# Early LayerNorm batches of x split into half-batch chunks: their loads, statistics schedule and semaphore counts

A Trainium2 kernel in raw Bass, reviewed for correctness before it was run.

## The reference

~~~python
import numpy as np
import jax
import jax.numpy as jnp
def _softmax(x, axis=-1):
    return jax.nn.softmax(x, axis=axis)
def _gelu(x):
    return jax.nn.gelu(x, approximate=True)
def _silu(x):
    return jax.nn.silu(x)
def _sigmoid(x):
    return jax.nn.sigmoid(x)
def _layernorm(x, axis=-1, eps=1e-05):
    m = jnp.mean(x, axis=axis, keepdims=True)
    v = jnp.var(x, axis=axis, keepdims=True)
    return (x - m) / jnp.sqrt(v + eps)
def _scatter_add(tgt, idx, src, axis=0):
    return tgt.at[idx].add(src)
def _segment_sum(src, seg, n):
    return jax.ops.segment_sum(src, seg, n)
kernel_name = 'mk_adj_preln_d1_adj_r2_4ea8b2'
def setup_inputs(seed: int=0):
    np.random.seed(seed)
    _w = jnp.asarray
    def _rec_inputs():
        import jax
        import jax.numpy as jnp
        _gk = jax.random.key(seed)
        x = -0.0002928 + 1 * jax.random.normal(jax.random.fold_in(_gk, 1), (8192, 128), jnp.float32)
        _w = (1.0 + jnp.arange(8192, dtype=jnp.float32)) ** (-0.5)
        _w = _w / _w.mean()
        _pij = jnp.clip(0.000488281 * _w[:, None] * _w[None, :], 0.0, 1.0)
        _a = jax.random.uniform(jax.random.fold_in(_gk, 2), (8192, 8192)) < _pij
        _a = jnp.logical_or(_a, jnp.eye(8192, dtype=bool))
        _af = _a.astype(jnp.float32)
        _af = _af * jax.random.uniform(jax.random.fold_in(_gk, 3), (8192, 8192), jnp.float32, 0.05, 1)
        adj = _af
        return (x, adj)
    x, adj = _rec_inputs()
    def _L0_gnn_setup():
        import jax, jax.numpy as jnp
        import numpy as np
        N, D_IN, D_OUT = (8192, 128, 128)
        key = jax.random.key(seed)
        k1, k2, k3, k4 = jax.random.split(key, 4)
        x = jax.random.normal(k1, (N, D_IN), dtype=jnp.float32)
        adj = jax.random.uniform(k2, (N, N), dtype=jnp.float32)
        W = jax.random.normal(k3, (D_IN, D_OUT), dtype=jnp.float32) / np.sqrt(D_IN)
        b = jax.random.normal(k4, (D_OUT,), dtype=jnp.float32) * 0.01
        return {'x': x, 'adj': adj, 'W': W, 'b': b}
    _L0_gnn_all = _L0_gnn_setup()
    _L0_gnn_in = {k: v for k, v in _L0_gnn_all.items() if k in ('W', 'b')}
    del _L0_gnn_all
    return {'x': x, 'adj': adj, 'L0_gnn_W': _L0_gnn_in['W'], 'L0_gnn_b': _L0_gnn_in['b']}
def reference(x, adj, L0_gnn_W, L0_gnn_b):
    import jax
    import jax.numpy as jnp
    def _L0_gnn_ref(x, adj, W, b):
        import jax, jax.numpy as jnp
        import numpy as np
        N, D_IN, D_OUT = (8192, 128, 128)
        support = jnp.matmul(x, W)
        out = jnp.matmul(adj, support) + b
        return jax.nn.relu(out)
    h = jnp.maximum(_layernorm(x, axis=-1), 0.0)
    x = x + _L0_gnn_ref(h, adj, L0_gnn_W, L0_gnn_b)
    return x
_drawn_inputs = setup_inputs
def setup_inputs(seed=0):
    import zlib
    import numpy as np
    out = dict(_drawn_inputs(seed))
    spreads = {}
    factors = {'L0_gnn_b': 8.0}
    for name, (base, spread) in spreads.items():
        noise = np.random.default_rng([zlib.crc32(name.encode()), seed]).standard_normal(out[name].shape)
        drawn = base * np.exp(spread * noise) if base else spread * noise
        out[name] = jnp.asarray(drawn.astype(out[name].dtype))
    for name, factor in factors.items():
        out[name] = (out[name] * factor).astype(out[name].dtype)
    return out
~~~

## The kernel before

This version passed the check below.

~~~python
import itertools
from contextlib import ExitStack
import concourse.bass as bass
from concourse import mybir
P = 128
BANK = 512
N = 8192
TILES = N // P
COL_BLOCKS = N // BANK
PSUM_BANKS = 8
WIDTHS = [6, 2, 6, 2]
DEPTHS = [1, 3, 1, 3]
FIRST_BLOCK = [0, 6, 8, 14]
FIRST_BANK = [0, 6, 0, 6]
STEPS = [-(-TILES // d) for d in DEPTHS]
FIRST_STEP = [sum(STEPS[:g]) for g in range(len(WIDTHS))]
ALL_STEPS = sum(STEPS)
LAST = ALL_STEPS - 1
RAW_SLOTS, HIGH_SLOTS, LOW_SLOTS = 4, 3, 2
WIDEST = max(w * d for w, d in zip(WIDTHS, DEPTHS)) * BANK
BATCHES = [(0, 1), (1, 4)] + [(t, t + 4) for t in range(4, TILES, 4)]
SUMMED_BY_DVE = 4
EARLY = 4
FOUR_PASS = 2
NARROW_UNTIL = 24
HALVED_SINGLY = range(4, 10)
LOW_AT_ONCE_UNTIL = 12
WARMING, WARM = 2, 448
X_SLOTS = 4
Z_SLOTS = 2
DRAIN_AT = [3, 6, 8, 11, 13, 16]
PROJECT_AFTER, FINISH_AFTER, STORE_AFTER = 1, 4, 9
OUT_SLOTS = 2
EPS = 1e-5
HALF = BANK // 2
ALU = mybir.AluOpType
ACT = mybir.ActivationFunctionType
AXIS = mybir.AxisListType
F32 = mybir.dt.float32
F32R = mybir.dt.float32r
def group_of(t):
    return max(g for g in range(len(WIDTHS)) if FIRST_STEP[g] <= t)
def depth_of(t):
    g = group_of(t)
    return min(DEPTHS[g], TILES - (t - FIRST_STEP[g]) * DEPTHS[g])
def split_of(t):
    g = group_of(t)
    if t == 0:
        return [1, 1, 2, 2]
    if g == 0:
        return [3, 3] if t < FOUR_PASS or t >= NARROW_UNTIL else [2, 2, 2]
    return [1] * WIDTHS[g] if t == LAST else [WIDTHS[g]]
def blocks_of(t, i):
    start = sum(split_of(t)[:i])
    return range(start, start + split_of(t)[i])
def columns_of(t, blocks):
    deep = depth_of(t) * BANK
    return slice(blocks[0] * deep, (blocks[-1] + 1) * deep)
HALVED_BEFORE = [0] * (FOUR_PASS + 1)
def parts_of(t):
    parts = [(i, blocks_of(t, i)) for i in range(len(split_of(t)))]
    if t in HALVED_SINGLY:
        i, blocks = parts.pop()
        parts += [(i, range(c, c + 1)) for c in blocks]
    return parts
def halved(t, i=None):
    while len(HALVED_BEFORE) <= t:
        HALVED_BEFORE.append(HALVED_BEFORE[-1] + len(parts_of(len(HALVED_BEFORE) - 1)))
    return HALVED_BEFORE[t] + (len(parts_of(t)) if i is None else i + 1)
def landed(t, i):
    return 16 * len([s for s in range(t % RAW_SLOTS, t + 1, RAW_SLOTS) if i < len(split_of(s))])
def load_step(j):
    late = 2 if j < 8 else 1
    return (j - 3) * 4 + late
def later_batch(t, behind):
    for j in range(SUMMED_BY_DVE, len(BATCHES)):
        if load_step(j) + behind == t:
            return j
    return None
def mean_at(t):
    return later_batch(t, 0)
def variance_at(t):
    return later_batch(t, 2)
def rectified_at(t):
    if t in (2, 5):
        return 2 if t == 2 else 3
    j = t // 4 + 2
    return j if t % 4 == 3 and SUMMED_BY_DVE <= j < len(BATCHES) else None
def squares_at(t):
    for behind in (1, 2):
        j = later_batch(t, behind)
        if j is not None:
            at = BATCHES[j][0] + (behind - 1) * 2
            return j, range(at, at + 2)
    return None
def x_slot(j):
    return max(j - 1, 0) % X_SLOTS
def drained_at(t, after):
    for g in range(len(WIDTHS) - 1):
        for c in range(WIDTHS[g]):
            if FIRST_STEP[g + 1] + DRAIN_AT[c] + after == t:
                return FIRST_BLOCK[g] + c
    return None
def bank_of(n):
    g = max(g for g in range(len(WIDTHS)) if FIRST_BLOCK[g] <= n)
    return FIRST_BANK[g] + n - FIRST_BLOCK[g]
def gnn_layer(nc, x_batches, x_blocks, adj_piece, W, b, out_blocks):
    with ExitStack() as ctx:
        def sb(name, shape, dt=F32):
            return ctx.enter_context(nc.sbuf_tensor(name, shape, dt))
        def sem(name):
            return ctx.enter_context(nc.semaphore(name))
        raw = sb("raw", [P, RAW_SLOTS, WIDEST])
        high = sb("high", [P, HIGH_SLOTS, WIDEST], F32R)
        low = sb("low", [P, LOW_SLOTS, WIDEST], F32R)
        h_high = sb("h_high", [P, TILES, P], F32R)
        h_low = sb("h_low", [P, TILES, P], F32R)
        x_sb = sb("x_sb", [P, X_SLOTS, BANK])
        z_sb = sb("z_sb", [P, Z_SLOTS, BANK])
        squares = sb("squares", [P, 4, P])
        neg_sum = sb("neg_sum", [P, TILES])
        neg_mean = sb("neg_mean", [P, TILES])
        sum_squares = sb("sum_squares", [P, TILES])
        var_eps = sb("var_eps", [P, TILES])
        minus_half = sb("minus_half", [P, TILES])
        rstd = sb("rstd", [P, TILES])
        unread = sb("unread", [P, 1])
        h_first = sb("h_first", [P, FOUR_PASS, P])
        stats = sb("stats", [P, BATCHES[SUMMED_BY_DVE - 1][1], 6])
        moments = sb("moments", [P, BATCHES[SUMMED_BY_DVE - 1][1], 2])
        W_sb = sb("W_sb", [P, P])
        W_high = sb("W_high", [P, P], F32R)
        W_low = sb("W_low", [P, P], F32R)
        bias = sb("bias", [P, 1])
        sum_high = sb("sum_high", [P, OUT_SLOTS, BANK], F32R)
        sum_low = sb("sum_low", [P, OUT_SLOTS, BANK], F32R)
        neg_bias = sb("neg_bias", [P, 1])
        last_sum = sb("last_sum", [P, BANK])
        warm = last_sum[:, 0:WARM]
        banks = ctx.enter_context(nc.psum_tensor("banks", [P, PSUM_BANKS, BANK], F32))
        raw_landed = [[sem(f"raw_landed{s}_{i}") for i in range(4 if s == 0 else 3)] for s in range(RAW_SLOTS)]
        x_landed = [sem(f"x_landed{s}") for s in range(X_SLOTS)]
        x_first_landed = sem("x_first_landed")
        res_landed = [sem(f"res_landed{s}") for s in range(X_SLOTS)]
        params_landed = sem("params_landed")
        constants_ready = sem("constants_ready")
        warm_ready = sem("warm_ready")
        stats_ready = sem("stats_ready")
        moments_ready = sem("moments_ready")
        centre_ready = sem("centre_ready")
        centred = sem("centred")
        h_first_ready = sem("h_first_ready")
        early_high = sem("early_high")
        early_low = sem("early_low")
        summed = sem("summed")
        mean_ready = sem("mean_ready")
        squared = sem("squared")
        var_ready = sem("var_ready")
        rstd_ready = sem("rstd_ready")
        z_ready = sem("z_ready")
        h_high_ready = sem("h_high_ready")
        h_low_ready = sem("h_low_ready")
        W_high_ready = sem("W_high_ready")
        W_low_ready = sem("W_low_ready")
        high_ready = sem("high_ready")
        low_ready = sem("low_ready")
        high_used = sem("high_used")
        products_done = sem("products_done")
        closing_products = sem("closing_products")
        sum_high_ready = sem("sum_high_ready")
        sum_low_ready = sem("sum_low_ready")
        projected = sem("projected")
        neg_bias_ready = sem("neg_bias_ready")
        x_biased = sem("x_biased")
        last_sum_ready = sem("last_sum_ready")
        last_projected = sem("last_projected")
        output_ready = sem("output_ready")
        stored = [sem(f"stored{s}") for s in range(X_SLOTS)]
        block = ctx.enter_context(nc.Block())
        def columns(t):
            g = group_of(t)
            return WIDTHS[g] * depth_of(t) * BANK
        def x_landed_count(j):
            return 16 * len([i for i in range(1, j + 1) if x_slot(i) == x_slot(j)])
        @block.sync
        def _(sp):
            def load_x(j):
                if j == 5:
                    sp.wait_ge(centred, EARLY)
                if j > 5:
                    sp.wait_ge(z_ready, BATCHES[j - X_SLOTS][1] - EARLY)
                sp.dma_start(x_sb[:, x_slot(j), :], x_batches[j]).then_inc(x_landed[x_slot(j)], 16)
            def load_piece(t, i):
                sp.dma_start(raw[:, t % RAW_SLOTS, columns_of(t, blocks_of(t, i))], adj_piece(t, i)) \
                  .then_inc(raw_landed[t % RAW_SLOTS][i], 16)
            def load_residual(n):
                if n < X_SLOTS:
                    sp.wait_ge(z_ready, TILES - EARLY)
                else:
                    sp.wait_ge(stored[n % X_SLOTS], 16 * (n // X_SLOTS))
                sp.dma_start(x_sb[:, n % X_SLOTS, :], x_blocks[n]).then_inc(res_landed[n % X_SLOTS], 16)
            def store(n):
                sp.wait_ge(output_ready, n + 1)
                sp.dma_start(out_blocks[n], x_sb[:, n % X_SLOTS, :]).then_inc(stored[n % X_SLOTS], 16)
            sp.dma_start(x_sb[:, 0, 0:P], x_batches[0]).then_inc(x_first_landed, 16)
            for i in (0, 2, 3):
                load_piece(0, i)
            for t in range(1, ALL_STEPS):
                if t == 2:
                    load_x(3)
                if RAW_SLOTS <= t < RAW_SLOTS + FOUR_PASS:
                    sp.wait_ge(products_done, t - RAW_SLOTS + 1)
                if t >= RAW_SLOTS + FOUR_PASS:
                    sp.wait_ge(low_ready, halved(t - RAW_SLOTS))
                for i in range(len(split_of(t))):
                    load_piece(t, i)
                if mean_at(t) is not None:
                    load_x(mean_at(t))
                if t == 30:
                    sp.dma_start(W_sb[:, :], W).then_inc(params_landed, 16)
                    sp.dma_start(bias[:, :], b).then_inc(params_landed, 16)
                n = drained_at(t, 0)
                if n is not None:
                    load_residual(n)
                n = drained_at(t, STORE_AFTER)
                if n is not None:
                    store(n)
            for n in range(FIRST_BLOCK[-1], COL_BLOCKS):
                load_residual(n)
            for t in range(ALL_STEPS, ALL_STEPS + STORE_AFTER):
                n = drained_at(t, STORE_AFTER)
                if n is not None:
                    store(n)
            for n in range(FIRST_BLOCK[-1], COL_BLOCKS - 1):
                store(n)
            n = COL_BLOCKS - 1
            sp.wait_ge(output_ready, n + 1)
            sp.dma_start(out_blocks[n][:, 0:HALF], x_sb[:, n % X_SLOTS, 0:HALF]).then_inc(stored[n % X_SLOTS], 16)
            for s in range(X_SLOTS):
                sp.wait_ge(stored[s], 16 * (COL_BLOCKS // X_SLOTS + (s == n % X_SLOTS)))
        @block.gpsimd
        def _(pool):
            nc.gpsimd.memset(minus_half[:, :], -0.5).then_inc(constants_ready, 1)
            pool.wait_ge(constants_ready, 1)
            for j, (first, end) in enumerate(BATCHES):
                pool.wait_ge(var_ready, j + 1)
                nc.gpsimd.tensor_tensor(rstd[:, first:end], var_eps[:, first:end],
                                        minus_half[:, first:end], ALU.pow).then_inc(rstd_ready, 1)
                if j < 2:
                    continue
                pool.wait_ge(rstd_ready, j + 1)
                if j < SUMMED_BY_DVE:
                    pool.wait_ge(centre_ready, j + 1)
                if j == 3:
                    pool.wait_ge(h_first_ready, FOUR_PASS)
                    pool.wait_ge(early_low, EARLY - FOUR_PASS)
                if j > 3:
                    pool.wait_ge(h_low_ready, BATCHES[j - Z_SLOTS][1] - EARLY)
                for t in range(first, end):
                    cols = slice(t % 4 * P, t % 4 * P + P)
                    nc.gpsimd.tensor_scalar(z_sb[:, x_slot(j) % Z_SLOTS, cols],
                                            x_sb[:, x_slot(j), cols],
                                            neg_mean[:, t:t + 1], rstd[:, t:t + 1],
                                            ALU.add, ALU.mult).then_inc(z_ready, 1)
            pool.wait_ge(params_landed, 32)
            nc.gpsimd.tensor_scalar(neg_bias[:, :], bias[:, :], -1.0, None, ALU.mult).then_inc(neg_bias_ready, 1)
            for n in range(COL_BLOCKS):
                pool.wait_ge(res_landed[n % X_SLOTS], 16 * (n // X_SLOTS + 1))
                nc.gpsimd.tensor_scalar(x_sb[:, n % X_SLOTS, :], x_sb[:, n % X_SLOTS, :], bias[:, 0:1], None,
                                        ALU.add).then_inc(x_biased, 1)
        @block.scalar
        def _(act):
            def square(j, tiles):
                act.wait_ge(mean_ready, j - SUMMED_BY_DVE + 1)
                for t in tiles:
                    cols = slice(t % 4 * P, t % 4 * P + P)
                    before = t - BATCHES[SUMMED_BY_DVE][0]
                    if before >= 4:
                        act.wait_ge(squared, before - 3)
                    nc.scalar.activation(squares[:, before % 4, :], x_sb[:, x_slot(j), cols], ACT.Square,
                                         bias=neg_mean[:, t:t + 1],
                                         accum_out=sum_squares[:, t:t + 1]).then_inc(squared, 1)
            def rectify(j):
                first, end = BATCHES[j]
                act.wait_ge(z_ready, end - EARLY)
                nc.scalar.activation(h_high[:, first:end, :],
                                     z_sb[:, x_slot(j) % Z_SLOTS, :].rearrange("p (t d) -> p t d", d=P),
                                     ACT.Relu).then_inc(h_high_ready, 1)
            def sum_to_high(n):
                if n >= OUT_SLOTS:
                    act.wait_ge(projected, n - OUT_SLOTS + 1)
                nc.scalar.activation(sum_high[:, n % OUT_SLOTS, :], banks[:, bank_of(n), :],
                                     ACT.Copy).then_inc(sum_high_ready, 1)
            act.wait_ge(warm_ready, 1)
            nc.scalar.activation(unread[:, :], warm[:, 0:1], ACT.Square)
            act.dma_start(raw[:, 0, columns_of(0, blocks_of(0, 1))], adj_piece(0, 1)).then_inc(raw_landed[0][1], 16)
            for j in (1, 2):
                first, end = BATCHES[j]
                at = first % 4 * P
                act.dma_start(x_sb[:, x_slot(j), at:at + (end - first) * P], x_batches[j]) \
                   .then_inc(x_landed[x_slot(j)], 16)
            for t in range(FOUR_PASS, ALL_STEPS):
                if t >= HIGH_SLOTS + FOUR_PASS:
                    act.wait_ge(low_ready, halved(t - HIGH_SLOTS))
                    act.wait_ge(high_used, t - HIGH_SLOTS - FOUR_PASS + 1)
                for part, (i, blocks) in enumerate(parts_of(t)):
                    cols = columns_of(t, blocks)
                    act.wait_ge(raw_landed[t % RAW_SLOTS][i], landed(t, i))
                    nc.scalar.activation(high[:, t % HIGH_SLOTS, cols], raw[:, t % RAW_SLOTS, cols],
                                         ACT.Copy).then_inc(high_ready, 1)
                    if part == (0 if t >= NARROW_UNTIL else len(parts_of(t)) - 1) and rectified_at(t) is not None:
                        rectify(rectified_at(t))
                if squares_at(t) is not None:
                    square(*squares_at(t))
                if t == 36:
                    act.wait_ge(params_landed, 32)
                    nc.scalar.activation(W_high[:, :], W_sb[:, :], ACT.Copy).then_inc(W_high_ready, 1)
                n = drained_at(t, 0)
                if n is not None:
                    act.wait_ge(products_done, FIRST_STEP[group_of(t)])
                    sum_to_high(n)
            n = COL_BLOCKS - 1
            act.wait_ge(closing_products, 1)
            sum_to_high(n - 1)
            act.wait_ge(closing_products, 2)
            for half in range(2):
                cols = slice(half * HALF, (half + 1) * HALF)
                nc.scalar.activation(last_sum[:, cols], banks[:, bank_of(n), cols],
                                     ACT.Copy).then_inc(last_sum_ready, 1)
            act.wait_ge(output_ready, n + 2)
            act.dma_start(out_blocks[n][:, HALF:BANK], x_sb[:, n % X_SLOTS, HALF:BANK]) \
               .then_inc(stored[n % X_SLOTS], 16)
        @block.vector
        def _(dve):
            def mean(j):
                first, end = BATCHES[j]
                order = j - SUMMED_BY_DVE + 1
                at = first % 4
                dve.wait_ge(x_landed[x_slot(j)], x_landed_count(j))
                nc.vector.tensor_reduce(neg_sum[:, first:end],
                                        x_sb[:, x_slot(j), at * P:(at + end - first) * P]
                                        .rearrange("p (t d) -> p t d", d=P),
                                        AXIS.X, ALU.add, negate=True).then_inc(summed, 1)
                dve.wait_ge(summed, order)
                nc.vector.tensor_scalar(neg_mean[:, first:end], neg_sum[:, first:end], 1.0 / P, None,
                                        ALU.mult).then_inc(mean_ready, 1)
            def variance(j):
                first, end = BATCHES[j]
                dve.wait_ge(squared, end - BATCHES[SUMMED_BY_DVE][0])
                nc.vector.tensor_scalar(var_eps[:, first:end], sum_squares[:, first:end], 1.0 / P, EPS,
                                        ALU.mult, ALU.add).then_inc(var_ready, 1)
            def statistics(j):
                first, end = BATCHES[j]
                if j == 0:
                    dve.wait_ge(x_first_landed, 16)
                else:
                    dve.wait_ge(x_landed[x_slot(j)], x_landed_count(j))
                for t in range(first, end):
                    cols = slice(t % 4 * P, t % 4 * P + P)
                    nc.vector.bn_stats(stats[:, t, :], x_sb[:, x_slot(j), cols]).then_inc(stats_ready, 1)
                dve.wait_ge(stats_ready, end)
                for t in range(first, end):
                    nc.vector.bn_aggr(moments[:, t, :], stats[:, t, :]).then_inc(moments_ready, 1)
                dve.wait_ge(moments_ready, end)
                nc.vector.tensor_scalar(var_eps[:, first:end], moments[:, first:end, 1], EPS, None,
                                        ALU.add).then_inc(var_ready, 1)
                nc.vector.tensor_scalar(neg_mean[:, first:end], moments[:, first:end, 0], -1.0, None,
                                        ALU.mult).then_inc(centre_ready, 1)
            def centre(t):
                cols = slice(t % 4 * P, t % 4 * P + P)
                nc.vector.tensor_scalar(z_sb[:, 0, cols], x_sb[:, 0, cols], neg_mean[:, t:t + 1], 0.0,
                                        ALU.add, ALU.max).then_inc(centred, 1)
            def whole(t):
                nc.vector.tensor_scalar(h_first[:, t, :], z_sb[:, 0, t * P:t * P + P], rstd[:, t:t + 1], None,
                                        ALU.mult).then_inc(h_first_ready, 1)
            def early_halves(t):
                cols = slice(t % 4 * P, t % 4 * P + P)
                nc.vector.tensor_scalar(h_high[:, t, :], z_sb[:, 0, cols], rstd[:, t:t + 1], None,
                                        ALU.mult).then_inc(early_high, 1)
                dve.wait_ge(early_high, t - FOUR_PASS + 1)
                nc.vector.scalar_tensor_tensor(h_low[:, t, :], z_sb[:, 0, cols], rstd[:, t:t + 1],
                                               h_high[:, t, :].bitcast(F32),
                                               ALU.mult, ALU.subtract).then_inc(early_low, 1)
            def rectified_low(j):
                first, end = BATCHES[j]
                dve.wait_ge(h_high_ready, j - 1)
                nc.vector.scalar_tensor_tensor(h_low[:, first:end, :],
                                               z_sb[:, x_slot(j) % Z_SLOTS, :]
                                               .rearrange("p (t d) -> p t d", d=P),
                                               0.0, h_high[:, first:end, :].bitcast(F32),
                                               ALU.max, ALU.subtract).then_inc(h_low_ready, end - first)
            def sum_to_low(n):
                dve.wait_ge(sum_high_ready, n + 1)
                nc.vector.tensor_tensor(sum_low[:, n % OUT_SLOTS, :], banks[:, bank_of(n), :],
                                        sum_high[:, n % OUT_SLOTS, :].bitcast(F32),
                                        ALU.subtract).then_inc(sum_low_ready, 1)
            def finish(n):
                dve.wait_ge(x_biased, n + 1)
                dve.wait_ge(projected, n + 1)
                nc.vector.scalar_tensor_tensor(x_sb[:, n % X_SLOTS, :], banks[:, bank_of(n), :], neg_bias[:, 0:1],
                                               x_sb[:, n % X_SLOTS, :], ALU.max, ALU.add) \
                  .then_inc(output_ready, 1)
            def finish_last(half):
                n = COL_BLOCKS - 1
                cols = slice(half * HALF, (half + 1) * HALF)
                dve.wait_ge(last_projected, half + 1)
                nc.vector.scalar_tensor_tensor(x_sb[:, n % X_SLOTS, cols], banks[:, half, 0:HALF],
                                               neg_bias[:, 0:1], x_sb[:, n % X_SLOTS, cols],
                                               ALU.max, ALU.add).then_inc(output_ready, 1)
            for cols in (slice(0, P), slice(P, WARM)):
                nc.vector.memset(warm[:, cols], 0.0).then_inc(warm_ready, 1)
            statistics(0)
            dve.wait_ge(centre_ready, 1)
            centre(0)
            dve.wait_ge(centred, 1)
            dve.wait_ge(rstd_ready, 1)
            whole(0)
            statistics(1)
            dve.wait_ge(centre_ready, 2)
            for t in range(1, EARLY):
                centre(t)
            dve.wait_ge(centred, EARLY)
            dve.wait_ge(rstd_ready, 2)
            whole(1)
            statistics(2)
            for t in range(FOUR_PASS, EARLY):
                early_halves(t)
            statistics(3)
            for t in range(FOUR_PASS, ALL_STEPS):
                if t >= LOW_SLOTS + FOUR_PASS:
                    dve.wait_ge(products_done, t - LOW_SLOTS + 1)
                for part, (_, blocks) in enumerate(parts_of(t)):
                    cols = columns_of(t, blocks)
                    dve.wait_ge(high_ready, halved(t, part))
                    nc.vector.tensor_tensor(low[:, t % LOW_SLOTS, cols], raw[:, t % RAW_SLOTS, cols],
                                            high[:, t % HIGH_SLOTS, cols].bitcast(F32),
                                            ALU.subtract).then_inc(low_ready, 1)
                    if part == (0 if t >= NARROW_UNTIL else len(parts_of(t)) - 1) and rectified_at(t) is not None:
                        rectified_low(rectified_at(t))
                if mean_at(t) is not None:
                    mean(mean_at(t))
                if variance_at(t) is not None:
                    variance(variance_at(t))
                if t == 28:
                    dve.wait_ge(h_first_ready, FOUR_PASS)
                    nc.vector.tensor_scalar(h_high[:, 0:FOUR_PASS, :], h_first[:, :, :], 1.0, None,
                                            ALU.mult).then_inc(early_high, 1)
                    dve.wait_ge(early_high, EARLY - FOUR_PASS + 1)
                    nc.vector.tensor_tensor(h_low[:, 0:FOUR_PASS, :], h_first[:, :, :],
                                            h_high[:, 0:FOUR_PASS, :].bitcast(F32),
                                            ALU.subtract).then_inc(early_low, 1)
                if t == 38:
                    dve.wait_ge(W_high_ready, 1)
                    nc.vector.tensor_tensor(W_low[:, :], W_sb[:, :], W_high[:, :].bitcast(F32),
                                            ALU.subtract).then_inc(W_low_ready, 1)
                n = drained_at(t, 0)
                if n is not None:
                    sum_to_low(n)
                n = drained_at(t, FINISH_AFTER)
                if n is not None:
                    if n == 0:
                        dve.wait_ge(neg_bias_ready, 1)
                    finish(n)
            n = COL_BLOCKS - 1
            sum_to_low(n - 1)
            finish(n - 1)
            dve.wait_ge(x_biased, n + 1)
            finish_last(0)
            finish_last(1)
        @block.tensor
        def _(pe):
            def product(t, c, k, h, tile, slot, start=False, stop=False):
                g = group_of(t)
                at = (c * depth_of(t) + k) * BANK
                return nc.tensor.matmul(banks[:, FIRST_BANK[g] + c, :],
                                        h[:, (t - FIRST_STEP[g]) * DEPTHS[g] + k, :],
                                        tile[:, slot, at:at + BANK], start=start, stop=stop)
            def high_is_there(t):
                if t < EARLY:
                    pe.wait_ge(early_high, t - FOUR_PASS + 1)
                elif t < TILES and t % 4 == 0:
                    pe.wait_ge(h_high_ready, t // 4)
            def low_is_there(t):
                if t < EARLY:
                    pe.wait_ge(early_low, t - FOUR_PASS + 1)
                elif t < TILES and t % 4 == 0:
                    pe.wait_ge(h_low_ready, t)
                elif t == TILES:
                    pe.wait_ge(early_low, EARLY - FOUR_PASS + 1)
            def project(n):
                slot = n % OUT_SLOTS
                out = banks[:, bank_of(n), :]
                if n == 0:
                    pe.wait_ge(W_low_ready, 1)
                pe.wait_ge(sum_low_ready, n + 1)
                nc.tensor.matmul(out, W_high[:, :], sum_high[:, slot, :], start=True, stop=False)
                nc.tensor.matmul(out, W_low[:, :], sum_high[:, slot, :], start=False, stop=False)
                nc.tensor.matmul(out, W_high[:, :], sum_low[:, slot, :], start=False, stop=True) \
                  .then_inc(projected, 1)
            pe.wait_ge(warm_ready, 2)
            for _ in range(WARMING):
                nc.tensor.matmul(banks[:, PSUM_BANKS - 1, 0:WARM], warm[:, 0:P], warm[:, :], start=True, stop=True)
            for t in range(FOUR_PASS):
                pe.wait_ge(h_first_ready, t + 1)
                for i in range(len(split_of(t))):
                    pe.wait_ge(raw_landed[t][i], 16)
                    for c in blocks_of(t, i):
                        last = nc.tensor.matmul(banks[:, FIRST_BANK[0] + c, :], h_first[:, t, :],
                                                raw[:, t, c * BANK:(c + 1) * BANK], start=t == 0, stop=False)
                last.then_inc(products_done, 1)
            for t in range(FOUR_PASS, LAST - 1):
                g = group_of(t)
                s = t - FIRST_STEP[g]
                opens, closes = s == 0, s == STEPS[g] - 1
                depths = range(depth_of(t))
                parts = parts_of(t)
                if opens and g >= 2:
                    pe.wait_ge(output_ready, FIRST_BLOCK[g - 1])
                def with_high(part):
                    pe.wait_ge(high_ready, halved(t, part))
                    if part == 0:
                        high_is_there(t)
                    for k in depths:
                        for c in parts[part][1]:
                            product(t, c, k, h_high, high, t % HIGH_SLOTS, start=opens and k == 0)
                    if part == 0:
                        low_is_there(t)
                    for k in depths:
                        for c in parts[part][1]:
                            last = product(t, c, k, h_low, high, t % HIGH_SLOTS)
                    if part == len(parts) - 1:
                        last.then_inc(high_used, 1)
                def with_low(part):
                    pe.wait_ge(low_ready, halved(t, part))
                    for k in depths:
                        for c in parts[part][1]:
                            last = product(t, c, k, h_high, low, t % LOW_SLOTS,
                                           stop=closes and k == depth_of(t) - 1)
                    if part == len(parts) - 1:
                        last.then_inc(products_done, 1)
                if len(parts) <= 2:
                    for part in range(len(parts)):
                        with_high(part)
                        with_low(part)
                elif t < LOW_AT_ONCE_UNTIL:
                    for part in range(len(parts)):
                        with_high(part)
                        if part == 0 or len(parts) == 3:
                            with_low(part)
                    if len(parts) > 3:
                        for part in range(1, len(parts)):
                            with_low(part)
                else:
                    with_high(0)
                    for part in range(1, len(parts)):
                        with_high(part)
                        with_low(part - 1)
                    with_low(len(parts) - 1)
                n = drained_at(t, PROJECT_AFTER)
                if n is not None:
                    project(n)
            for c in range(WIDTHS[-1]):
                for t in (LAST - 1, LAST):
                    pe.wait_ge(high_ready, halved(t, c if t == LAST else None))
                    for h in (h_high, h_low):
                        for k in range(depth_of(t)):
                            product(t, c, k, h, high, t % HIGH_SLOTS)
                    pe.wait_ge(low_ready, halved(t, c if t == LAST else None))
                    for k in range(depth_of(t)):
                        last = product(t, c, k, h_high, low, t % LOW_SLOTS, stop=t == LAST and k == depth_of(t) - 1)
                last.then_inc(closing_products, 1)
            project(COL_BLOCKS - 2)
            pe.wait_ge(output_ready, FIRST_BLOCK[-1])
            for half in range(2):
                pe.wait_ge(last_sum_ready, half + 1)
                nc.tensor.matmul(banks[:, half, 0:HALF], W_sb[:, :], last_sum[:, half * HALF:(half + 1) * HALF],
                                 start=True, stop=True).then_inc(last_projected, 1)
def kernel(x, adj, L0_gnn_W, L0_gnn_b):
    import numpy as np
    import concourse.bacc as bacc
    from concourse.bass_utils import run_bass_kernel_spmd
    nc = bacc.Bacc("TRN2", target_bir_lowering=False, num_devices=1)
    x, adj = np.asarray(x), np.asarray(adj)
    tiles = x.reshape(TILES, P, P).transpose(1, 0, 2)
    arrays = {
        "x_blocks": np.ascontiguousarray(x.T.reshape(P, COL_BLOCKS, BANK).transpose(1, 0, 2)),
        "W": np.ascontiguousarray(L0_gnn_W),
        "b": np.ascontiguousarray(L0_gnn_b).reshape(P, 1),
    }
    for j, (first, end) in enumerate(BATCHES):
        arrays[f"x{j}"] = np.ascontiguousarray(tiles[:, first:end]).reshape(P, (end - first) * P)
    of = {}
    runs = [list(run) for _, run in itertools.groupby(range(ALL_STEPS),
                                                      lambda t: (group_of(t), depth_of(t), split_of(t)))]
    for run in runs:
        g, deep = group_of(run[0]), depth_of(run[0])
        k0 = (run[0] - FIRST_STEP[g]) * DEPTHS[g]
        rows = adj[FIRST_BLOCK[g] * BANK:(FIRST_BLOCK[g] + WIDTHS[g]) * BANK, k0 * P:(k0 + len(run) * deep) * P]
        rows = rows.reshape(WIDTHS[g], BANK, len(run), deep, P)
        for i in range(len(split_of(run[0]))):
            name = f"adj{run[0]}_{i}"
            blocks = blocks_of(run[0], i)
            part = rows[blocks[0]:blocks[-1] + 1].transpose(2, 4, 0, 3, 1)
            arrays[name] = np.ascontiguousarray(part).reshape(len(run), P, len(blocks) * deep * BANK)
            for at, t in enumerate(run):
                of[t, i] = name, at
    ap = {name: nc.dram_tensor(name, a.shape, F32, kind="ExternalInput").ap() for name, a in arrays.items()}
    out = nc.dram_tensor("out_blocks", (COL_BLOCKS, P, BANK), F32, kind="ExternalOutput").ap()
    gnn_layer(nc, [ap[f"x{j}"] for j in range(len(BATCHES))], ap["x_blocks"],
              lambda t, i: ap[of[t, i][0]][of[t, i][1]], ap["W"], ap["b"], out)
    result = run_bass_kernel_spmd(nc, [arrays], core_ids=[0]).results[0]["out_blocks"]
    return np.ascontiguousarray(result.transpose(0, 2, 1)).reshape(N, P)
~~~

## The change

Batches 4 and 5 of the input rows are now loaded and reduced in two pieces of two tiles each, so the early steps of the adjacency stream carry smaller extra loads and less LayerNorm work at a time. A `CHUNKS` list replaces `BATCHES` where the loads on SP, the means, squares and variances from batch 4 on, and the reciprocal root are scheduled. `BATCHES` still governs slot reuse and the rectified halves. Waits on `var_ready`, `rstd_ready`, `mean_ready`, `summed` and `x_landed` are recounted per chunk.

~~~diff
--- before.py
+++ after.py
@@ -19,8 +19,11 @@
 RAW_SLOTS, HIGH_SLOTS, LOW_SLOTS = 4, 3, 2
 WIDEST = max(w * d for w, d in zip(WIDTHS, DEPTHS)) * BANK
 BATCHES = [(0, 1), (1, 4)] + [(t, t + 4) for t in range(4, TILES, 4)]
 SUMMED_BY_DVE = 4
+IN_HALVES = range(4, 6)
+CHUNKS = [(j, at, min(at + (2 if j in IN_HALVES else 4), end)) for j, (first, end) in enumerate(BATCHES)
+          for at in range(first, end, 2 if j in IN_HALVES else 4)]
 EARLY = 4
 FOUR_PASS = 2
 NARROW_UNTIL = 24
 HALVED_SINGLY = range(4, 10)
@@ -68,31 +71,35 @@
         HALVED_BEFORE.append(HALVED_BEFORE[-1] + len(parts_of(len(HALVED_BEFORE) - 1)))
     return HALVED_BEFORE[t] + (len(parts_of(t)) if i is None else i + 1)
 def landed(t, i):
     return 16 * len([s for s in range(t % RAW_SLOTS, t + 1, RAW_SLOTS) if i < len(split_of(s))])
-def load_step(j):
+def load_step(k):
+    j, first, _ = CHUNKS[k]
     late = 2 if j < 8 else 1
-    return (j - 3) * 4 + late
-def later_batch(t, behind):
-    for j in range(SUMMED_BY_DVE, len(BATCHES)):
-        if load_step(j) + behind == t:
-            return j
+    return (j - 3) * 4 + late + (first - BATCHES[j][0])
+def variance_step(k):
+    _, first, end = CHUNKS[k]
+    return load_step(k) + (end - first) // 2
+def mean_at(t):
+    for k in range(SUMMED_BY_DVE, len(CHUNKS)):
+        if load_step(k) == t:
+            return k
     return None
-def mean_at(t):
-    return later_batch(t, 0)
 def variance_at(t):
-    return later_batch(t, 2)
+    for k in range(SUMMED_BY_DVE, len(CHUNKS)):
+        if variance_step(k) == t:
+            return k
+    return None
 def rectified_at(t):
     if t in (2, 5):
         return 2 if t == 2 else 3
     j = t // 4 + 2
     return j if t % 4 == 3 and SUMMED_BY_DVE <= j < len(BATCHES) else None
 def squares_at(t):
-    for behind in (1, 2):
-        j = later_batch(t, behind)
-        if j is not None:
-            at = BATCHES[j][0] + (behind - 1) * 2
-            return j, range(at, at + 2)
+    for k in range(SUMMED_BY_DVE, len(CHUNKS)):
+        if load_step(k) < t <= variance_step(k):
+            at = CHUNKS[k][1] + (t - load_step(k) - 1) * 2
+            return k, range(at, at + 2)
     return None
 def x_slot(j):
     return max(j - 1, 0) % X_SLOTS
 def drained_at(t, after):
@@ -103,9 +110,9 @@
     return None
 def bank_of(n):
     g = max(g for g in range(len(WIDTHS)) if FIRST_BLOCK[g] <= n)
     return FIRST_BANK[g] + n - FIRST_BLOCK[g]
-def gnn_layer(nc, x_batches, x_blocks, adj_piece, W, b, out_blocks):
+def gnn_layer(nc, x_chunks, x_blocks, adj_piece, W, b, out_blocks):
     with ExitStack() as ctx:
         def sb(name, shape, dt=F32):
             return ctx.enter_context(nc.sbuf_tensor(name, shape, dt))
         def sem(name):
@@ -179,18 +186,21 @@
         block = ctx.enter_context(nc.Block())
         def columns(t):
             g = group_of(t)
             return WIDTHS[g] * depth_of(t) * BANK
-        def x_landed_count(j):
-            return 16 * len([i for i in range(1, j + 1) if x_slot(i) == x_slot(j)])
+        def x_landed_count(k):
+            return 16 * len([i for i in range(1, k + 1) if x_slot(CHUNKS[i][0]) == x_slot(CHUNKS[k][0])])
         @block.sync
         def _(sp):
-            def load_x(j):
+            def load_x(k):
+                j, first, end = CHUNKS[k]
+                at = first % 4 * P
                 if j == 5:
                     sp.wait_ge(centred, EARLY)
                 if j > 5:
                     sp.wait_ge(z_ready, BATCHES[j - X_SLOTS][1] - EARLY)
-                sp.dma_start(x_sb[:, x_slot(j), :], x_batches[j]).then_inc(x_landed[x_slot(j)], 16)
+                sp.dma_start(x_sb[:, x_slot(j), at:at + (end - first) * P], x_chunks[k]) \
+                  .then_inc(x_landed[x_slot(j)], 16)
             def load_piece(t, i):
                 sp.dma_start(raw[:, t % RAW_SLOTS, columns_of(t, blocks_of(t, i))], adj_piece(t, i)) \
                   .then_inc(raw_landed[t % RAW_SLOTS][i], 16)
             def load_residual(n):
@@ -201,9 +211,9 @@
                 sp.dma_start(x_sb[:, n % X_SLOTS, :], x_blocks[n]).then_inc(res_landed[n % X_SLOTS], 16)
             def store(n):
                 sp.wait_ge(output_ready, n + 1)
                 sp.dma_start(out_blocks[n], x_sb[:, n % X_SLOTS, :]).then_inc(stored[n % X_SLOTS], 16)
-            sp.dma_start(x_sb[:, 0, 0:P], x_batches[0]).then_inc(x_first_landed, 16)
+            sp.dma_start(x_sb[:, 0, 0:P], x_chunks[0]).then_inc(x_first_landed, 16)
             for i in (0, 2, 3):
                 load_piece(0, i)
             for t in range(1, ALL_STEPS):
                 if t == 2:
@@ -241,15 +251,15 @@
         @block.gpsimd
         def _(pool):
             nc.gpsimd.memset(minus_half[:, :], -0.5).then_inc(constants_ready, 1)
             pool.wait_ge(constants_ready, 1)
-            for j, (first, end) in enumerate(BATCHES):
-                pool.wait_ge(var_ready, j + 1)
+            for k, (j, first, end) in enumerate(CHUNKS):
+                pool.wait_ge(var_ready, k + 1)
                 nc.gpsimd.tensor_tensor(rstd[:, first:end], var_eps[:, first:end],
                                         minus_half[:, first:end], ALU.pow).then_inc(rstd_ready, 1)
                 if j < 2:
                     continue
-                pool.wait_ge(rstd_ready, j + 1)
+                pool.wait_ge(rstd_ready, k + 1)
                 if j < SUMMED_BY_DVE:
                     pool.wait_ge(centre_ready, j + 1)
                 if j == 3:
                     pool.wait_ge(h_first_ready, FOUR_PASS)
@@ -269,10 +279,11 @@
                 nc.gpsimd.tensor_scalar(x_sb[:, n % X_SLOTS, :], x_sb[:, n % X_SLOTS, :], bias[:, 0:1], None,
                                         ALU.add).then_inc(x_biased, 1)
         @block.scalar
         def _(act):
-            def square(j, tiles):
-                act.wait_ge(mean_ready, j - SUMMED_BY_DVE + 1)
+            def square(k, tiles):
+                act.wait_ge(mean_ready, k - SUMMED_BY_DVE + 1)
+                j = CHUNKS[k][0]
                 for t in tiles:
                     cols = slice(t % 4 * P, t % 4 * P + P)
                     before = t - BATCHES[SUMMED_BY_DVE][0]
                     if before >= 4:
@@ -296,9 +307,9 @@
             act.dma_start(raw[:, 0, columns_of(0, blocks_of(0, 1))], adj_piece(0, 1)).then_inc(raw_landed[0][1], 16)
             for j in (1, 2):
                 first, end = BATCHES[j]
                 at = first % 4 * P
-                act.dma_start(x_sb[:, x_slot(j), at:at + (end - first) * P], x_batches[j]) \
+                act.dma_start(x_sb[:, x_slot(j), at:at + (end - first) * P], x_chunks[j]) \
                    .then_inc(x_landed[x_slot(j)], 16)
             for t in range(FOUR_PASS, ALL_STEPS):
                 if t >= HIGH_SLOTS + FOUR_PASS:
                     act.wait_ge(low_ready, halved(t - HIGH_SLOTS))
@@ -331,22 +342,22 @@
             act.dma_start(out_blocks[n][:, HALF:BANK], x_sb[:, n % X_SLOTS, HALF:BANK]) \
                .then_inc(stored[n % X_SLOTS], 16)
         @block.vector
         def _(dve):
-            def mean(j):
-                first, end = BATCHES[j]
-                order = j - SUMMED_BY_DVE + 1
+            def mean(k):
+                j, first, end = CHUNKS[k]
+                order = k - SUMMED_BY_DVE + 1
                 at = first % 4
-                dve.wait_ge(x_landed[x_slot(j)], x_landed_count(j))
+                dve.wait_ge(x_landed[x_slot(j)], x_landed_count(k))
                 nc.vector.tensor_reduce(neg_sum[:, first:end],
                                         x_sb[:, x_slot(j), at * P:(at + end - first) * P]
                                         .rearrange("p (t d) -> p t d", d=P),
                                         AXIS.X, ALU.add, negate=True).then_inc(summed, 1)
                 dve.wait_ge(summed, order)
                 nc.vector.tensor_scalar(neg_mean[:, first:end], neg_sum[:, first:end], 1.0 / P, None,
                                         ALU.mult).then_inc(mean_ready, 1)
-            def variance(j):
-                first, end = BATCHES[j]
+            def variance(k):
+                _, first, end = CHUNKS[k]
                 dve.wait_ge(squared, end - BATCHES[SUMMED_BY_DVE][0])
                 nc.vector.tensor_scalar(var_eps[:, first:end], sum_squares[:, first:end], 1.0 / P, EPS,
                                         ALU.mult, ALU.add).then_inc(var_ready, 1)
             def statistics(j):
@@ -586,10 +597,10 @@
         "x_blocks": np.ascontiguousarray(x.T.reshape(P, COL_BLOCKS, BANK).transpose(1, 0, 2)),
         "W": np.ascontiguousarray(L0_gnn_W),
         "b": np.ascontiguousarray(L0_gnn_b).reshape(P, 1),
     }
-    for j, (first, end) in enumerate(BATCHES):
-        arrays[f"x{j}"] = np.ascontiguousarray(tiles[:, first:end]).reshape(P, (end - first) * P)
+    for k, (_, first, end) in enumerate(CHUNKS):
+        arrays[f"x{k}"] = np.ascontiguousarray(tiles[:, first:end]).reshape(P, (end - first) * P)
     of = {}
     runs = [list(run) for _, run in itertools.groupby(range(ALL_STEPS),
                                                       lambda t: (group_of(t), depth_of(t), split_of(t)))]
     for run in runs:
@@ -605,8 +616,8 @@
             for at, t in enumerate(run):
                 of[t, i] = name, at
     ap = {name: nc.dram_tensor(name, a.shape, F32, kind="ExternalInput").ap() for name, a in arrays.items()}
     out = nc.dram_tensor("out_blocks", (COL_BLOCKS, P, BANK), F32, kind="ExternalOutput").ap()
-    gnn_layer(nc, [ap[f"x{j}"] for j in range(len(BATCHES))], ap["x_blocks"],
+    gnn_layer(nc, [ap[f"x{k}"] for k in range(len(CHUNKS))], ap["x_blocks"],
               lambda t, i: ap[of[t, i][0]][of[t, i][1]], ap["W"], ap["b"], out)
     result = run_bass_kernel_spmd(nc, [arrays], core_ids=[0]).results[0]["out_blocks"]
     return np.ascontiguousarray(result.transpose(0, 2, 1)).reshape(N, P)
~~~

## The check

The check is the build for the chip, then a run in the instruction-level simulator with its race detector on. The run must end, and the outputs must be finite and agree with the reference within bounds. The ways it can end:

A. it passes
B. a data race: two accesses to the same memory (SBUF, PSUM or DRAM) that nothing orders, a PSUM bank conflict among them
C. a semaphore race: a wait that different increments can meet, or an increment or clear that is not ordered with a wait and can change what the wait sees
D. deadlock or hang: instructions wait on each other for ever, whether the build finds the cycle, the simulator stops, or the run times out
E. NaN or inf turns up in an output or on the way
F. wrong values: finite, but they differ from the reference by more than the check allows
G. a read of memory that was never written or still holds another tile's data, or an access out of bounds
H. the build refuses the kernel: no space, an operand or instruction that the hardware rules do not allow, or a check of the builder such as low-precision accumulation
I. the chip stops the program with an error

## The review, before the run

**Schedule.** `CHUNKS` has 19 entries. Entries 0–3 equal batches 0–3, entries 4 and 5 are tiles 12–14 and 14–16, entries 6 and 7 are 16–18 and 18–20, and entry k is batch k−2 from k=8 on. `load_step` gives 6, 8, 10, 12, 14, 18, 21 and so on. `variance_step` gives 7, 9, 11, 13, 16, 20, 23 and so on. Each square range covers its chunk once and no two chunks claim one step.

**Compute semaphores.**
- `var_ready` rises once per chunk in chunk order, and Pool waits for `k + 1`. `rstd_ready` follows the same count.
- `mean_ready` and `summed` use `k - SUMMED_BY_DVE + 1`, one increment per chunk from one in-order engine. Safe.
- `squared` still counts tiles. Chunk 4 waits for 2, chunk 5 for 4, chunk 6 for 6. Safe.
- `z_ready` and `h_low_ready` count tiles, so their batch-based waits keep their meaning.

**Progress.** `rectify(4)` at step 11 needs chunk 5's variance from step 9. `rectify(5)` at step 15 needs chunk 7's from step 13. At step 11 ACT rectifies before squaring chunk 6, whose mean was taken at step 10, and DVE's variance follows. No cycle was found.

**Buffers and shapes.** Chunk 5 fills columns 256–511 of x slot 3 while chunk 4 uses 0–255, so they are disjoint. Slot 0 is reused after `centred` reaches 4, and later slots after `z_ready`. The z slot and column formulas are unchanged. DRAM arrays are `[128, 256]` for halves and match their destinations. The reduce starts at `at = first % 4`, which is 2 for the second half. Arithmetic per tile is unchanged, and PSUM use is untouched.

**DMA semaphores: the least trusted place.** `load_x` signals every chunk with `.then_inc(x_landed[x_slot(j)], 16)`. Both halves of batch 4 therefore increment `x_landed[3]`, and both halves of batch 5 increment `x_landed[0]`. `mean(k)` waits for `x_landed_count(k)`: 16 for chunk 4, 32 for chunk 5, 32 for chunk 6, 48 for chunk 7.

Those intermediate values are sound only if the second half is issued after the first half's wait has passed, or after the first half is known to have landed. SP issues chunk 4 at its step 6 and chunk 5 at its step 8. The gate at step 8 is `sp.wait_ge(low_ready, halved(t - RAW_SLOTS))`, which is `halved(4)` = 3+3+4 = 10.

DVE executes `mean(4)` at step 6, after its lows there bring `low_ready` to 18. SP may thus queue chunk 5 while DVE is still two steps short of waiting on chunk 4. `load_x` adds no wait for j=4. For j=5 it adds only `centred`, which was complete long before.

Chunks 6 and 7 repeat this. Chunk 7 needs `low_ready` at `halved(8)` = 26, reached at DVE step 8, while `mean(6)` comes at step 10. SP leads by four steps and the halves are two apart, so nothing closes the gap.

The Trainium skill, "DMA: Bandwidth & Descriptors", says a transfer raises its semaphore through up to 16 separately finishing engines, that completion is not FIFO per issuing engine, and that two transfers in flight should not share a semaphore. Here `x_landed[3] >= 16` can be met by some increments of chunk 4 and some of chunk 5, with part of chunk 4 still missing. DVE would then reduce unlanded columns.

The old code never did this. Each slot's next load on `x_landed` was gated on consumers of the previous one. `params_landed` is shared by two loads, but it is awaited only at the total of 32. `raw_landed` is reused only after `products_done` or `low_ready` proves that the earlier wait passed.

The final values may still come out right when chunk 4 lands first, but a detector that works from ordering should reject the wait. What remains for a pass is a detector that treats transfers of one queue as finishing in order.

Chances: A 0.13, B 0.05, C 0.77, D 0.02, E 0.005, F 0.01, G 0.01, H 0.003, I 0.002.

Forecast: C.

## The result

The version failed with a semaphore race.

~~~text
SemaphoreRace: DVE (I-1931) waits for semaphore $116 x_landed3 >= 16, which can be met by SP (I-77) (incremented it to 16) and also by SP (I-86) (incremented it to 32): on hardware the wait may pass after either.
~~~

## The repair

A later version passed the same check. Against the failing version:

~~~diff
--- before.py
+++ after.py
@@ -147,6 +147,7 @@
         banks = ctx.enter_context(nc.psum_tensor("banks", [P, PSUM_BANKS, BANK], F32))
         raw_landed = [[sem(f"raw_landed{s}_{i}") for i in range(4 if s == 0 else 3)] for s in range(RAW_SLOTS)]
         x_landed = [sem(f"x_landed{s}") for s in range(X_SLOTS)]
+        x_second_landed = [sem(f"x_second_landed{s}") for s in range(X_SLOTS)]
         x_first_landed = sem("x_first_landed")
         res_landed = [sem(f"res_landed{s}") for s in range(X_SLOTS)]
         params_landed = sem("params_landed")
@@ -188,7 +189,10 @@
             g = group_of(t)
             return WIDTHS[g] * depth_of(t) * BANK
         def x_landed_count(k):
-            return 16 * len([i for i in range(1, k + 1) if x_slot(CHUNKS[i][0]) == x_slot(CHUNKS[k][0])])
+            return 16 * len([i for i in range(1, k + 1) if x_semaphore(i) is x_semaphore(k)])
+        def x_semaphore(k):
+            j, first, _ = CHUNKS[k]
+            return x_landed[x_slot(j)] if j < 2 or first == BATCHES[j][0] else x_second_landed[x_slot(j)]
         @block.sync
         def _(sp):
             def load_x(k):
@@ -199,7 +203,7 @@
                 if j > 5:
                     sp.wait_ge(z_ready, BATCHES[j - X_SLOTS][1] - EARLY)
                 sp.dma_start(x_sb[:, x_slot(j), at:at + (end - first) * P], x_chunks[k]) \
-                  .then_inc(x_landed[x_slot(j)], 16)
+                  .then_inc(x_semaphore(k), 16)
             def load_piece(t, i):
                 sp.dma_start(raw[:, t % RAW_SLOTS, columns_of(t, blocks_of(t, i))], adj_piece(t, i)) \
                   .then_inc(raw_landed[t % RAW_SLOTS][i], 16)
@@ -347,7 +351,7 @@
                 j, first, end = CHUNKS[k]
                 order = k - SUMMED_BY_DVE + 1
                 at = first % 4
-                dve.wait_ge(x_landed[x_slot(j)], x_landed_count(k))
+                dve.wait_ge(x_semaphore(k), x_landed_count(k))
                 nc.vector.tensor_reduce(neg_sum[:, first:end],
                                         x_sb[:, x_slot(j), at * P:(at + end - first) * P]
                                         .rearrange("p (t d) -> p t d", d=P),
~~~

## Which parts matter

Each of these was run through the same check:

- only the part of the repair at lines 150 to 150 (from `x_first_landed = sem("x_first_landed")`) of the failing version: failed with a semaphore race, as before
- the repair without its part at lines 202 to 202 (from `.then_inc(x_landed[x_slot(j)], 16)`) of the failing version: failed with a semaphore race, as before
- the repair without its part at lines 350 to 350 (from `dve.wait_ge(x_landed[x_slot(j)], x_landed_count(k))`) of the failing version: failed with a data race ("RaceCondition: Single-core race (core 0) / READ(x_sb) without proper synchronization with prior op WRITE(x_sb) that updates x_second_landed3 to 16, but this READ only waited on x_second_landed3 >= 0. The prior op is SDMA packets on HWDGE queue of SP (qSPDynamicHW) engines 0,1,2,3,4,5,6,7,8,9,10,11,12,13,14,15 (#29 on engine 0). / Prior Instruction I-86 :  SP DMACopy out=[dt.float32@x_sb_set+1792:[[2048, 128], [1, 256]]] in=[dt.float32@x5_set:[[256, 128], [1, 256]]] queue=qSPDynamicHW mode=Copy oob_is_err=True cce_op=AluOpType.bypass single_packet=False a")

## Why

**The fault.** The change splits batches 4 and 5 into two loads each, but both halves of a batch still signal one semaphore:

`.then_inc(x_landed[x_slot(j)], 16)`

For batch 4, `x_slot(4)` is 3. Chunk 4 (tiles 12–14) and chunk 5 (tiles 14–16) therefore both raise `x_landed3`. `x_landed_count` gives 16 for chunk 4 and 32 for chunk 5. The first number identifies chunk 4 only if chunk 5 is issued after the wait for 16 has passed or after chunk 4 is known to have landed.

**Nothing ensures that.**
- SP issues chunk 4 at its step 6 and chunk 5 at its step 8. The gate at step 8 is `sp.wait_ge(low_ready, halved(t - RAW_SLOTS))`, which is `halved(4)` = 3 + 3 + 4 = 10.
- DVE reaches 10 at the end of its step-4 subtractions. It executes `mean(4)` only after those of step 6.
- `load_x` adds no wait for j = 4.

Both transfers may thus be outstanding when DVE waits for 16.

**Tie to the message.** No other wait on `x_landed3` asks for 16: batches 0–3 use slots 0, 0, 1 and 2, and batch 8 comes later with a larger count. I-1931 is therefore the wait in `mean` for chunk 4. I-77, which brought the count to 16, is the chunk 4 load. I-86, which brought it to 32, is the chunk 5 load. The data-race message of the partial run confirms this: there I-86 reads `x5_set` into `x_sb_set+1792`, and 1792 = 3·512 + 256, the second half of slot 3.

**The repair.** `x_semaphore(k)` sends a second half to `x_second_landed` and everything else to `x_landed`. The load, the wait and the count must all use it. The counts become:

| Chunk | Semaphore | Wait |
|---|---|---|
| 4 | `x_landed[3]` | 16 |
| 5 | `x_second_landed[3]` | 16 |
| 6 | `x_landed[0]` | 32 |
| 7 | `x_second_landed[0]` | 16 |

This is a cure. Each wait now counts only its own load and earlier loads whose waits are already known to have passed.

**What the partial runs decide.**
- Declaring `x_second_landed` alone left the same race.
- Without `.then_inc(x_semaphore(k), 16)`, both halves signal `x_landed` again and the semaphore race stays.
- Without `dve.wait_ge(x_semaphore(k), x_landed_count(k))`, chunk 5's wait becomes `x_landed[3] >= 16`, which chunk 4 alone satisfies. The reduce then reads the second half unordered, and the tool reported a data race in which the read waited only for `x_second_landed3 >= 0`.

The new filter inside `x_landed_count` was not removed on its own. By arithmetic, the old filter would make chunk 5 wait for 32 on a semaphore that receives only 16, which could never be met (not run). The test `j < 2 or` changes nothing, because chunk 1 already starts at `BATCHES[1][0]` and chunk 0 signals `x_first_landed`.

The chunk schedule, Pool's `var_ready` and `rstd_ready` counts, and the square ranges are untouched by the repair and passed with it.

**Not settled.** The tool named only the pair on `x_landed3`. By the same reasoning, chunk 6's wait for 32 on `x_landed0` can be met partly by chunk 7: that load needs `low_ready` at 26, reached at DVE step 8, while `mean(6)` comes at step 10. No run of the failing version reported this pair. Whether output values were wrong is not shown.

## On a chip

It can do harm on a chip. The Trainium skill, "DMA: Bandwidth & Descriptors", says the engines of one transfer finish independently and that two transfers in flight on one semaphore can fill a count early, with stale partitions observed on trn2; here DVE could compute means from partitions of chunk 4 that have not landed. In the code SP queues six adjacency pieces between the two halves, so at least one engine would have to lag far behind another; how often that happens is not shown.

## The review in hindsight

The review forecast C and named the mechanism, the semaphore and the value that the tool reported. The deciding step was comparing SP's gate for the second load with DVE's place in the code: "SP may thus queue chunk 5 while DVE is still two steps short of waiting on chunk 4." It did not stop at counts that add up (16, 32, 32, 48) but asked whether the second increment could exist before the first wait had passed.

It also checked why the earlier sharing of `x_landed` was sound, namely that each slot's next load on it was gated on consumers of the previous one. One further clue went unmentioned: the code already gave batch 0 its own `x_first_landed`, although batches 0 and 1 share slot 0.

## What to carry to other kernels

When one load is split into pieces, do not let the pieces share the old completion semaphore with waits at intermediate counts. Disjoint destinations and correct totals are not enough: find the line that keeps the second piece from being issued before the wait for the first has passed, or give it its own semaphore. Then check that the increment, the wait and the computed count all moved to the new semaphore; leaving the increment behind kept the semaphore race, and leaving the wait behind made a data race.
